# A change to a kernel

A Trainium2 kernel in raw Bass. Each change is traced through the code before it is run; then its result is given, and at the end why.

## The inputs

From the reference program:

~~~python
kernel_name = 'mk_flamingo_gated_d1_seqx_r4_c2dca7'
~~~

The reference program's inputs, by name, type and shape:

~~~text
x: float32 [32, 256, 256]
ctx_768: float32 [32, 77, 192]
g_xattn: float32 [1]
g_ffn: float32 [1]
L0_xattn_Wq: float32 [256, 512]
L0_xattn_Wk: float32 [192, 512]
L0_xattn_Wv: float32 [192, 512]
L0_xattn_Wout: float32 [512, 256]
L0_xattn_bout: float32 [256]
L0_ffn_Wg: float32 [16, 256]
L0_ffn_W1: float32 [16, 256, 256]
L0_ffn_W2: float32 [16, 128, 256]
L0_ffn_Ws1: float32 [256, 512]
L0_ffn_Ws2: float32 [256, 256]
~~~

## The kernel

This version passes the check below. Parts that the changes do not touch are left out, as marked.

~~~python
from contextlib import ExitStack
from itertools import islice
import concourse.bass as bass
from concourse import mybir
ALU = mybir.AluOpType
ACT = mybir.ActivationFunctionType
AX = mybir.AxisListType
F32 = mybir.dt.float32
F32R = mybir.dt.float32r
BF16 = mybir.dt.bfloat16
I32 = mybir.dt.int32
P = 128
B, N, D = 32, 256, 256
# ... lines 14 to 16 left out
E, HID = 16, 128
HS = 2 * HID
T = B * N
TILES = T // P
DC = D // P
GB = 4
GROUPS = B // GB
GK = GB * CK
HK = H * CK
HALF = HK // 2
CHOICES = 2
SLOT_TILES = TILES + E
PAIRS = SLOT_TILES // 2
ROW = 2 * D + 4
WHALF = DC * D + D
WROW = 2 * WHALF
FAR = 1 << 20
REGION = T + 2 * P
SLOT_ROWS = E // 2 * REGION
ROWS = SLOT_ROWS + P
LN_EPS = 1e-5
SCALE = DH ** -0.5
MPAR = DC * GB * HK
KP = 96
def wait(eng, sem, value):
    if not isinstance(value, int) or value > 0:
        eng.wait_ge(sem, value)
# ... lines 44 to 46 left out
    last = None
# ... lines 48 to 50 left out
        last = nc.tensor.matmul(out, ll, rh, start=False, stop=stop and n == len(pairs) - 1)
# ... lines 52 to 57 left out
def allocator(nc, ctx):
    def sb(name, shape, dt=F32):
        return ctx.enter_context(nc.sbuf_tensor(name, shape, dt))
    def ps(name, shape):
        return ctx.enter_context(nc.psum_tensor(name, shape, F32))
    def sem(name):
        return ctx.enter_context(nc.semaphore(name))
# ... lines 65 to 70 left out
def linked(eng, chain, before):
    step = [0]
    def link(ins):
        step[0] += 1
        ins.then_inc(chain, 1)
        eng.wait_ge(chain, before + step[0])
# ... lines 77 to 80 left out
    for _ in range(3):
# ... lines 82 to 105 left out
    sb, ps, sem = allocator(nc, ctx)
# ... lines 107 to 118 left out
    a.V = [sb(f"V_{s}", [KP, 4, 4, DH], F32R) for s in ("hi", "lo")]
# ... lines 120 to 131 left out
def load_group(sp, c, a, g):
    sp.dma_start(a.ctx_raw[:, 0, :], c.ctxT[0:P, bass.ds(g * GK, GK)]).then_inc(a.ctx_in, 16)
    for first in (0, CD - P):
        sp.dma_start(a.ctx_raw[first:first + CD - P, 1, :], c.ctxT[P:CD, bass.ds(g * GK, GK)]).then_inc(a.ctx_in, 16)
def load_x_side(sp, c, a, b, par):
    sp.dma_start(a.xT_raw[par][:, :, :],
                 c.xT[:, bass.ds(b * N, N)].rearrange("(c p) n -> p c n", p=P)).then_inc(a.xT_in[par], 16)
    sp.dma_start(a.ctxb_raw[par][:, 0, :], c.ctxT[0:P, bass.ds(b * CK, CK)]).then_inc(a.ctxb_in[par], 16)
    for first in (0, CD - P):
# ... lines 141 to 148 left out
def high(nc, out, source, done):
    nc.scalar.activation(out, source, ACT.Copy).then_inc(done, 1)
def low(nc, lo, hi, source, done):
    nc.vector.tensor_tensor(lo, source, f32(hi), ALU.subtract).then_inc(done, 1)
# ... lines 153 to 156 left out
def split_group(engine, eng, a, g):
    eng.wait_ge(a.ctx_hi, g + 1)
    engine.tensor_tensor(a.ctxM[1][:, :], a.ctx_raw[:, 0, :], f32(a.ctxM[0][:, 0, :]),
                            ALU.subtract).then_inc(a.ctx_first, 1)
    eng.wait_ge(a.ctx_first, g + 1)
    engine.tensor_tensor(a.ctxM[0][CD - P:P, 1, :], a.ctx_raw[CD - P:P, 1, :],
                            f32(a.ctxM[0][CD - P:P, 1, :]), ALU.subtract).then_inc(a.ctx_split, 1)
    eng.wait_ge(a.ctx_split, g + 1)
# ... lines 165 to 169 left out
def split_batch(nc, pool, a, b, par):
    pool.wait_ge(a.x_hi, 2 * b + 2)
    nc.gpsimd.tensor_tensor(a.xT[par][1][:, :, :], a.xT_raw[par][:, :, :], f32(a.xT[par][0][:, :, :]),
                            ALU.subtract).then_inc(a.x_split, 1)
    nc.gpsimd.tensor_tensor(a.ctxb[par][1][:, :], a.ctxb_raw[par][:, 0, :],
                            f32(a.ctxb[par][0][:, 0, :]), ALU.subtract).then_inc(a.cb_first, 1)
    pool.wait_ge(a.cb_first, b + 1)
    nc.gpsimd.tensor_tensor(a.ctxb[par][0][CD - P:P, 1, :], a.ctxb_raw[par][CD - P:P, 1, :],
                            f32(a.ctxb[par][0][CD - P:P, 1, :]), ALU.subtract).then_inc(a.cb_split, 1)
# ... lines 179 to 209 left out
def M_out(a, s, parity, cc, h):
    region = a.M[s][:, bass.ds(parity * MPAR + cc * GB * HK, GB * HK)]
# ... lines 212 to 222 left out
    for _ in range(count):
        nc.tensor.matmul(bank[:, 0:operand.shape[1]], c.ident[:, :], operand, start=True, stop=True)
def prepare(nc, c, a):
    XB = 2
    FIRST = 4 * GB
    with ExitStack() as ctx:
        sb, ps, sem = allocator(nc, ctx)
# ... lines 230 to 249 left out
        def head_rows(w, j, at=None):
            return w[half(j if at is None else at), :].rearrange("p (q j) d -> p q j d", j=2)[:, :, j, :]
        with nc.Block(no_gpsimd_drain=True) as block:
            @block.sync
            def _(sp):
# ... lines 255 to 263 left out
                sp.dma_start(gates[:, 0:1], c.g_xattn.broadcast_to((P, 1))).then_inc(gates_in, 16)
                sp.dma_start(gates[:, 1:2], c.g_ffn.broadcast_to((P, 1))).then_inc(gates_in, 16)
                sp.dma_start(c.bias[:, :], c.bout.broadcast_to((P, D))).then_inc(gates_in, 16)
# ... lines 267 to 273 left out
                for par in range(2):
                    at = (FIRST - 4 + 2 * par) * P
# ... lines 276 to 283 left out
            def _(pool):
                nc.gpsimd.memset(c.ident[:, :], 0.0).then_inc(ident_done, 1)
                pool.wait_ge(ident_done, 1)
                nc.gpsimd.affine_select(out=c.ident[:, :], in_=c.ident[:, :], compare_op=ALU.not_equal, fill=1.0,
                                        base=0, pattern=[[-1, P]], channel_multiplier=1).then_inc(ident_done, 1)
# ... lines 289 to 292 left out
                nc.gpsimd.memset(c.blank[:, 0:2 * D], 0.0).then_inc(c.blank_made, 1)
                nc.gpsimd.memset(c.blank[:, 2 * D:2 * D + 2].bitcast(I32), FAR).then_inc(c.blank_made, 1)
                nc.gpsimd.memset(c.blank[:, 2 * D + 2:], 0.0).then_inc(c.blank_made, 1)
# ... lines 296 to 303 left out
            def _(pe):
# ... lines 305 to 329 left out
            def _(act):
# ... lines 331 to 363 left out
            def _(v):
                v.wait_ge(wq_in, 16)
                nc.vector.tensor_reduce(qmean[:, :], wq_raw[:, :, :], AX.X, ALU.add).then_inc(qmean_done, 1)
                v.wait_ge(qmean_done, 1)
                nc.vector.tensor_scalar(qmean[:, :], qmean[:, :], 1.0 / D, None, ALU.mult).then_inc(qmean_scaled, 1)
                v.wait_ge(qmean_scaled, 1)
                for q in range(4):
                    nc.vector.tensor_scalar(wq_raw[:, q, :], wq_raw[:, q, :], qmean[:, q:q + 1], SCALE,
                                            ALU.subtract, ALU.mult).then_inc(centred, 1)
# ... lines 373 to 399 left out
                nc.vector.tensor_scalar(c.bias[:, :], c.bias[:, :], c.tanh_g[:, 0:1], None, ALU.mult)
# ... lines 401 to 403 left out
                nc.vector.tensor_scalar(wo_raw[:, :, :], wo_raw[:, :, :], c.tanh_g[:, 0:1], None,
                                        ALU.mult).then_inc(wo_scaled, 1)
# ... lines 406 to 410 left out
def attend(nc, c, a):
    with ExitStack() as ctx:
        sb, ps, sem = allocator(nc, ctx)
        ctxb, xT, x_tok, M, PT, V = a.ctxb, a.xT, a.x_tok, a.M, a.PT, a.V
# ... lines 415 to 440 left out
        def M_at(s, parity, cc, q, lo, size):
            return M[s][:, bass.ds(parity * MPAR + (cc * GB + q) * HK + lo, size)]
        def groups(eng, body):
            for g in range(GROUPS):
                body(g, g == 0, g == GROUPS - 1)
        def exists(g):
            return not isinstance(g, int) or g < GROUPS
        def makes_K(g, q):
            return exists(g + 1) and (q < GB - 1 or exists(g + 2))
        with nc.Block(no_gpsimd_drain=True) as block:
            @block.sync
            def _(sp):
                def store(b, par):
                    sp.wait_ge(x1_done, 2 * b + 2)
                    sp.dma_start(c.x1[bass.ds(b * N, N), :].rearrange("(i p) d -> p i d", p=P),
# ... lines 456 to 467 stand in the diff
                        if not (last and q >= GB - 2):
                            sp.wait_ge(a.x_split, b + 1)
                            sp.wait_ge(a.cb_split, b + 1)
                            load_x_side(sp, c, a, b + 2, par)
# ... lines 472 to 477 left out
                sp.wait_ge(c.blank_made, 3)
                blank_rows(c.rows1)
                blank_rows(c.rows0)
                store(B - 1, (B - 1) % 2)
            @block.gpsimd
            def _(pool):
                def norm(b, i):
                    pool.wait_ge(inv_done, 2 * b + i + 1)
                    pr = prob[i][:, :].rearrange("p (h k) -> p h k", h=H)
                    nc.gpsimd.tensor_tensor(pr, pr, row_sum[i][:, :].unsqueeze(2).broadcast_to((P, H, CK)),
                                            ALU.mult).then_inc(normed, 1)
                def body(g, first, last):
                    for q in range(GB):
# ... lines 491 to 498 left out
                        nc.gpsimd.tensor_tensor(xr, xr, c.bias[:, :].unsqueeze(1).broadcast_to((P, 2, D)),
                                                ALU.add).then_inc(biased, 1)
# ... lines 501 to 509 left out
                norm_of_stats(nc.gpsimd, linked(pool, rstd_chain, LN_AHEAD_STEPS * (GROUPS - 2)), c, 0, known2, var2[:, :], work2[:, :])
            @block.tensor
            def _(pe):
# ... lines 513 to 598 left out
            def _(act):
                def exponentials(b, i):
                    act.wait_ge(sub_done, 2 * b + i + 1)
                    nc.scalar.activation(prob[i][:, :], prob[i][:, :], ACT.Exp,
                                         scale=c.rstd1[:, bass.ds(2 * b + i, 1)]).then_inc(exp_done, 1)
# ... lines 604 to 660 left out
            def _(v):
                S = ps_s[:, :, 0:HALF].rearrange("p a (h k) -> p a h k", h=4)
                def subtract_max(b, i):
                    v.wait_ge(score_done, 2 * b + i + 1)
                    mx = row_max[i][:, :].rearrange("p (a h) -> p a h", a=2)
                    nc.vector.tensor_reduce(mx, S, AX.X, ALU.max).then_inc(max_done, 1)
                    v.wait_ge(max_done, 2 * b + i + 1)
                    wait(v, PT_done, 4 * b + 2 * i - 2)
                    nc.vector.tensor_tensor(prob[i][:, :].rearrange("p (a h k) -> p a h k", a=2, h=4), S,
                                            mx.unsqueeze(3).broadcast_to((P, 2, 4, CK)),
                                            ALU.subtract).then_inc(sub_done, 1)
                def sums(b, i):
                    v.wait_ge(exp_done, 2 * b + i + 1)
                    wait(v, normed, 2 * b + i - 1)
                    nc.vector.tensor_reduce(row_sum[i][:, :], prob[i][:, :].rearrange("p (h k) -> p h k", h=H),
                                            AX.X, ALU.add).then_inc(sum_done, 1)
# ... lines 677 to 681 left out
                def residual(b, b_half, par):
                    v.wait_ge(biased, b + 1)
                    wait(v, x1_out[par], 16 * b_half)
                    for i in range(2):
                        v.wait_ge(out_done, 2 * b + i + 1)
                        nc.vector.tensor_tensor(x1_tok[par][:, i, :], ps_o[i][:, 0:D], x_tok[par][:, i, :],
                                                ALU.add).then_inc(x1_done, 1)
                        v.wait_ge(x1_done, 2 * b + i + 1)
                        nc.vector.bn_stats(c.stats2[:, bass.ds((2 * b + i) * 6, 6)],
# ... lines 691 to 729 left out
def mix(nc, c):
    STEPS = TILES // 4
    NX = 5
    NW = 2
    K2 = CHOICES * E
    with ExitStack() as ctx:
        sb, ps, sem = allocator(nc, ctx)
# ... lines 737 to 740 left out
        wg_raw, wg = sb("wg_raw", [P, DC, E]), sb("wg", [P, DC, 2 * E], F32R)
        row = [sb(f"row{i}", [P, 4, ROW]) for i in range(NX)]
        spare = row[NX - 1][:, :, :].rearrange("p i d -> p (i d)")
        ws1_raw = spare[:, 0:DC * 2 * HS].rearrange("p (k h) -> p k h", k=DC)
        ws2_raw = spare[:, DC * 2 * HS:DC * 2 * HS + 2 * D].rearrange("p (k h) -> p k h", k=2)
        yT = [[sb(f"cyT{i}_{s}", [P, DC, 512], F32R) for s in ("hi", "lo")] for i in range(2)]
        a = [sb(f"ca{i}", [P, 512]) for i in range(2)]
        aT = [[sb(f"caT{i}_{s}", [P, 2, 512], F32R) for s in ("hi", "lo")] for i in range(2)]
        w_raw = [sb(f"w_raw{i}", [P, WHALF]) for i in range(NW)]
        after, ones = sb("after", [P, P], BF16), sb("ones", [P, P], BF16)
        keep, tile_start = sb("keep", [P, 4 * E]), sb("tile_start", [P, 1])
        start, reached, sign = sb("start", [P, K2]), sb("reached", [P, K2]), sb("sign", [P, K2])
        tokens = sb("tokens", [P, TILES], I32)
        logits, rest = sb("logits", [P, 4, E]), sb("rest", [P, 4, E])
        equal, order = sb("equal", [P, 4 * E]), sb("order", [P, 4 * E])
        top = [sb(f"top{k}", [P, 4]) for k in range(CHOICES)]
        mask = [sb(f"mask{i}", [P, 4, CHOICES, E], BF16) for i in range(2)]
        signed = [sb(f"signed{i}", [P, 4, CHOICES, E], BF16) for i in range(2)]
        gap, half, over = (sb(name, [P, 4, E + 1]) for name in ("gap", "half", "over"))
        total = sb("total", [P, 4])
        spot = sb("spot", [P, 4, K2])
        slot1 = sb("slot1", [P, TILES], I32)
# ... lines 763 to 768 stand in the diff
        ps_o = [ps(f"ps_co{i}", [P, 2, D]) for i in range(2)]
        ps_r = ps("ps_r", [P, 512])
        ps_l = ps_r[:, 0:4 * 2 * E].rearrange("p (t e) -> p t e", t=4)
        ps_before, ps_count = ps_r[:, 256:256 + 4 * K2], ps_r[:, 384:384 + K2]
        ps_table = ps_r[0:1, 0:2 * CHOICES * SLOT_TILES]
# ... lines 774 to 779 left out
        w_hi, w_lo = sem("expert_w_hi"), sem("expert_w_lo")
        y_ready, noted = sem("cy_ready"), sem("noted")
        yT_done, yT_hi, yT_lo = sem("cyT_done"), sem("cyT_hi"), sem("cyT_lo")
        g_done, u_done, silu_done, a_done = sem("g_done"), sem("u_done"), sem("csilu_done"), sem("ca_done")
# ... lines 784 to 790 stand in the diff
            return t[:, :].unsqueeze(2).broadcast_to((P, 4, n))
        def by_choice(t):
            return t[:, :].rearrange("p (k e) -> p k e", e=E)
        def tail_of(G):
            return row[G % NX][:, :, 2 * D:]
        with nc.Block(no_gpsimd_drain=True) as block:
            @block.sync
            def _(sp):
                def load_weights(e):
                    wait(sp, w_lo, e - NW + 1)
                    at, raw = raw_in[e % NW], w_raw[e % NW]
                    sp.dma_start(raw[:, 0:DC * D].rearrange("p (k h) -> p k h", k=DC),
                                 c.W1[e].rearrange("(k p) h -> p k h", p=P)).then_inc(at, 16)
                    sp.dma_start(raw[:, DC * D:WHALF], c.W2[e]).then_inc(at, 16)
                def load_rows(G):
                    u = G % NX
                    wait(sp, scattered[u], 64 * (G // NX))
                    sp.dma_start(row[u][:, :, 0:D], c.x1[G * 512:(G + 1) * 512, :].rearrange("(i p) d -> p i d", p=P)
# ... lines 809 to 821 left out
                sp.wait_ge(ws_lo, 2)
                load_rows(4)
                for G in range(STEPS):
                    if NX <= G + 3 < STEPS:
# ... lines 826 to 834 stand in the diff
                exact = dict(allow_small_or_imprecise_dtypes=True)
                steps = [0]
                def link(ins):
                    steps[0] += 1
                    ins.then_inc(consts, 1)
                    pool.wait_ge(consts, steps[0])
                link(g.memset(ones[:, :], 1.0))
                link(g.memset(after[:, :], 1.0))
                link(g.affine_select(out=after[:, :], in_=after[:, :], compare_op=ALU.is_gt, fill=0.0, base=0,
                                     pattern=[[1, P]], channel_multiplier=-1))
                link(g.memset(keep[:, :], 1.0))
                link(g.memset(by_tile(keep)[:, :, 0], 0.0))
                for regions in (start, reached):
                    link(g.iota(regions[:, :].rearrange("p (k e o) -> p k e o", k=CHOICES, o=2),
                                [[0, CHOICES], [REGION, E // 2], [REGION - 1, 2]], base=0, channel_multiplier=0,
                                **exact))
                link(g.iota(sign[:, :].rearrange("p (e o) -> p e o", o=2), [[0, K2 // 2], [-2, 2]], base=1,
                            channel_multiplier=0, **exact))
                link(g.iota(tokens[:, :], [[P, TILES]], base=0, channel_multiplier=1))
                pool.wait_ge(ws_hi, 1)
                g.tensor_tensor(ws1[1][:, :, :], ws1_raw, f32(ws1[0][:, :, :]), ALU.subtract).then_inc(ws_lo, 1)
                pool.wait_ge(ws_hi, 2)
                g.tensor_tensor(ws2[1][:, :, :], ws2_raw, f32(ws2[0][:, :, :]), ALU.subtract).then_inc(ws_lo, 1)
                link(g.iota(tile_start[:, :], [[0, 1]], base=0, channel_multiplier=P, **exact))
                link(g.memset(zeros[:, :], 0.0))
                def note(G):
                    wait(pool, scattered[G % NX], 64 * (G // NX))
                    g.tensor_copy(tail_of(G)[:, :, 0].bitcast(I32), tokens[:, 4 * G:4 * G + 4]).then_inc(noted, 1)
                def low_weights(e):
                    pool.wait_ge(w_hi, e + 1)
                    wait(pool, aT_lo, 2 * e)
                    g.tensor_tensor(c.w_split[:, e, 1, :], w_raw[e % NW][:, :], f32(c.w_split[:, e, 0, :]),
                                    ALU.subtract).then_inc(w_lo, 1)
                def scatter(G):
                    pool.wait_ge(noted, G + 1)
                    for i in range(4):
                        if i % 2 == 0:
                            pool.wait_ge(added, 2 * G + i // 2 + 1)
                        t = 4 * G + i
                        pool.indirect_dma_start(c.rows1, bass.IndirectOffsetOnAxis(slot1[:, t:t + 1], 0),
                                                row[G % NX][:, i, :], None).then_inc(scattered[G % NX], 16)
                for G in range(STEPS + 1):
# ... lines 877 to 882 stand in the diff
                    pool.wait_ge(scattered[u], 64 * len(range(u, STEPS, NX)))
                pool.wait_ge(w_lo, E)
                pool.wait_ge(consts, 11)
            @block.tensor
            def _(pe):
                def transpose_y(G):
                    pe.wait_ge(y_ready, G + 1)
                    wait(pe, yT_lo, 2 * G)
                    for k in range(DC):
                        for i in range(4):
                            last = nc.tensor.transpose(ps_y[k][:, i * P:(i + 1) * P],
                                                       row[G % NX][:, i, D + k * P:D + (k + 1) * P], c.ident[:, :])
                        last.then_inc(yT_done, 1)
                def score(G):
# ... lines 897 to 899 left out
                    for i in range(4):
                        token, out = slice(i * P, (i + 1) * P), ps_l[:, i, :]
                        for k in range(DC):
                            nc.tensor.matmul(out, hi[:, k, token], wg[:, k, :], start=k == 0, stop=False)
                            last = nc.tensor.matmul(out[:, 0:E], lo[:, k, token], wg[:, k, 0:E], start=False,
                                                    stop=k == DC - 1)
                    last.then_inc(l_done, 1)
                def hidden(G, n):
                    r = G % 2
                    for half_, first, done in ((0, HS + n * P, g_done), (1, n * P, u_done)):
# ... lines 910 to 913 left out
                        products(nc, ps_h[j % 3][:, :], [
                            (ws1[0][:, k, first:first + P], ws1[1][:, k, first:first + P],
                             yT[r][0][:, k, :], yT[r][1][:, k, :]) for k in range(DC)]).then_inc(done, 1)
                def rank(G):
# ... lines 918 to 920 left out
                    for d in range(1, 4):
                        nc.tensor.matmul(ps_before[:, d * K2:], ones[:, :], m[:, 0:(4 - d) * K2],
                                         start=False, stop=d == 3)
                    for t in range(4):
                        last = nc.tensor.matmul(ps_count, ones[:, :], m[:, t * K2:(t + 1) * K2],
# ... lines 926 to 957 left out
                pe.wait_ge(table_ready, 1)
                for n, column in enumerate((1, 0, 3, 2)):
                    last = nc.tensor.matmul(ps_table[:, n * SLOT_TILES:(n + 1) * SLOT_TILES],
                                            table[0:SLOT_TILES, column:column + 1], c.ident[0:SLOT_TILES, 0:SLOT_TILES],
                                            start=True, stop=True)
                last.then_inc(table_rows, 1)
                busy(nc, c, ps_h[0], c.stats2[:, :], 11)
            @block.scalar
            def _(act):
# ... lines 967 to 998 left out
                nc.scalar.activation(wg[:, :, 0:E], wg_raw[:, :, :], ACT.Copy).then_inc(wg_hi, 1)
# ... lines 1000 to 1019 left out
            def _(v):
                V = nc.vector
                steps = [0]
                def link(ins):
                    steps[0] += 1
                    ins.then_inc(chain, 1)
                    v.wait_ge(chain, steps[0])
                def low_yT(G):
                    for k in range(DC):
                        v.wait_ge(yT_hi, 2 * G + k + 1)
                        V.tensor_tensor(yT[G % 2][1][:, k, :], ps_y[k][:, :], f32(yT[G % 2][0][:, k, :]),
                                        ALU.subtract).then_inc(yT_lo, 1)
                def choose(G):
                    v.wait_ge(l_done, G + 1)
                    at = ps_l
                    link(V.tensor_copy(logits[:, :, :], at[:, :, 0:E]))
                    link(V.tensor_tensor(logits[:, :, :], at[:, :, E:], logits[:, :, :], ALU.add))
                    source = logits
                    for k in range(CHOICES):
                        link(V.tensor_reduce(top[k][:, :], source[:, :, :], AX.X, ALU.max))
                        link(V.tensor_tensor(by_tile(equal), source[:, :, :], per_tile(top[k], E), ALU.is_equal))
                        link(V.tensor_tensor_scan(order[:, :], keep[:, :], equal[:, :], 0.0, ALU.mult, ALU.add))
                        chosen = V.scalar_tensor_tensor(mask[G % 2][:, :, k, :], by_tile(order), 1.0, by_tile(equal),
                                                        ALU.is_equal, ALU.mult)
                        if k == 0:
                            link(chosen)
                            link(V.scalar_tensor_tensor(rest[:, :, :], mask[G % 2][:, :, 0, :], -3e38, logits[:, :, :],
                                                        ALU.mult, ALU.add))
# ... lines 1048 to 1050 left out
                    V.tensor_tensor(signed[G % 2][:, :, :, :].rearrange("p t k e -> p t (k e)"),
                                    mask[G % 2][:, :, :, :].rearrange("p t k e -> p t (k e)"),
                                    sign[:, :].unsqueeze(1).broadcast_to((P, 4, K2)), ALU.mult).then_inc(masked, 1)
                def gaps(G):
                    V.tensor_tensor(gap[:, :, 0:E], logits[:, :, :], per_tile(top[0], E), ALU.subtract
                                    ).then_inc(gap_ready, 1)
                    V.tensor_tensor(gap[:, :, E], top[1][:, :], top[0][:, :], ALU.subtract).then_inc(gap_ready, 1)
                def weigh(G):
                    v.wait_ge(tanh_done, G + 1)
                    link(V.tensor_scalar(over[:, :, :], half[:, :, :], -1.0, 1.0, ALU.mult, ALU.add))
                    link(V.reciprocal(over[:, :, :], over[:, :, :]))
                    link(V.scalar_tensor_tensor(over[:, :, :], half[:, :, :], 1.0, over[:, :, :], ALU.add, ALU.mult))
                    link(V.tensor_reduce(total[:, :], over[:, :, 0:E], AX.X, ALU.add))
                    link(V.reciprocal(total[:, :], total[:, :]))
                    tail = tail_of(G)
                    link(V.tensor_scalar(tail[:, :, 2], total[:, :], c.tanh_g[:, 1:2], None, ALU.mult))
                    V.tensor_tensor(tail[:, :, 3], over[:, :, E], tail[:, :, 2], ALU.mult)
                def place(G):
# ... lines 1069 to 1071 left out
                    link(V.tensor_tensor(spot[:, :, :], before, reached[:, :].unsqueeze(1).broadcast_to((P, 4, K2)),
                                         ALU.add))
                    V.tensor_tensor(reached[:, :], ps_count, reached[:, :], ALU.add).then_inc(counted, 1)
                    v.wait_ge(counted, G + 1)
                    link(V.tensor_tensor(spot[:, :, :], spot[:, :, :],
                                         mask[G % 2][:, :, :, :].rearrange("p t k e -> p t (k e)"), ALU.mult))
                    with nc.allow_low_precision(reason="one whole number, the other terms are zero"):
                        V.tensor_reduce(tail_of(G)[:, :, 1].bitcast(I32), spot[:, :, 0:E], AX.X, ALU.add
                                        ).then_inc(placed, 1)
                        V.tensor_reduce(slot1[:, 4 * G:4 * G + 4], spot[:, :, E:], AX.X, ALU.add
                                        ).then_inc(placed, 1)
                def low_aT(G, n):
                    v.wait_ge(aT_hi, 2 * G + n + 1)
                    V.tensor_tensor(aT[G % 2][1][:, n, :], a[n][:, :], f32(aT[G % 2][0][:, n, :]),
                                    ALU.subtract).then_inc(aT_lo, 1)
                def multiply(G, n):
                    j = 4 * G + 2 * n + 1
                    v.wait_ge(silu_done, 2 * G + n + 1)
                    v.wait_ge(u_done, 2 * G + n + 1)
                    V.tensor_tensor(a[n][:, :], ps_h[j % 3][:, :], a[n][:, :], ALU.mult).then_inc(a_done, 1)
                def add_x1(G):
                    for b in range(2):
# ... lines 1094 to 1105 stand in the diff
                    link(V.tensor_copy(padded[:, :], padded_i[:, :]))
                    for k in range(CHOICES):
                        mine = slice(k * E, (k + 1) * E)
                        link(V.tensor_tensor_scan(ends[:, mine], padded[:, mine], zeros[:, :], 0.0, ALU.add, ALU.add))
                    link(V.tensor_scalar(passed[:, :], ends[:, :], tile_start[:, 0:1], None, ALU.is_le))
                    link(V.tensor_reduce(table[:, 0:CHOICES], by_choice(passed), AX.X, ALU.add))
                    link(V.tensor_scalar(table[:, 0:CHOICES], table[:, 0:CHOICES], float(E - 1), float(WROW), ALU.min,
                                         ALU.mult))
                    link(V.scalar_tensor_tensor(at_row[:, :], padded[:, :], tile_start[:, 0:1], ends[:, :], ALU.add,
                                                ALU.subtract))
# ... lines 1116 to 1122 stand in the diff
                    link(V.tensor_reduce(table[:, CHOICES:], by_choice(at_row), AX.X, ALU.add))
# ... lines 1124 to 1129 stand in the diff
                v.wait_ge(consts, 9)
                low_yT(0)
                choose(0)
                gaps(0)
# ... lines 1134 to 1140 stand in the diff
                        multiply(G - 1, 1)
                        low_aT(G - 1, 0)
                        low_aT(G - 1, 1)
                    if G + 1 < STEPS:
# ... lines 1145 to 1157 left out
                v.wait_ge(consts, 11)
                tables()
                add_x1(STEPS - 1)
                rows_of_tables()
# ... lines 1162 to 1175 stand in the diff
    YROW, META_AT = D, 2 * D
    with ExitStack() as ctx:
        sb, ps, sem = allocator(nc, ctx)
        row = [sb(f"prow{i}", [P, 2, ROW]) for i in range(U)]
        yT = [[sb(f"eyT{i}_{s}", [P, DC, 2 * P], F32R) for s in ("hi", "lo")] for i in range(2)]
        silu = [sb(f"silu{i}", [P, 2, HID]) for i in range(2)]
        a = [sb(f"a{i}", [P, 2, HID]) for i in range(2)]
        aT = [[sb(f"aT{i}_{s}", [P, 2, P], F32R) for s in ("hi", "lo")] for i in range(2)]
        ps_y = [ps(f"ps_ey{i}", [P, DC, 2 * P]) for i in range(2)]
        ps_h = [ps(f"ps_h{i}", [P, 2, 2 * HID]) for i in range(2)]
        ps_a = [ps(f"ps_a{i}", [P, 2 * DC, P]) for i in range(2)]
# ... lines 1187 to 1193 stand in the diff
            sem("aT_done"), sem("aT_hi"), sem("aT_lo"), sem("z_done"), sem("final"))
        def rounds(eng, step, first, lag=0):
            last = first + ROUNDS
            for j in range(first, last):
                for u in range(U):
                    step(U * j + u, u, j)
            for u in range(lag):
                step(U * last + u, u, last)
        def inside(first):
            return lambda q: not isinstance(q, int) or U * first <= q < U * (first + ROUNDS)
        with nc.Block(no_gpsimd_drain=True) as block:
            @block.sync
            def _(sp):
                def load(dram, q):
                    u = q % U
                    wait(sp, scattered[u], 32 * (q // U))
                    with ExitStack() as registers:
                        held = [registers.enter_context(sp.register(f"rows_{q}_{i}")) for i in range(2)]
                        first = 2 * q
                        sp.load(held, c.rows_at[0:1, first:first + 2])
# ... lines 1214 to 1232 stand in the diff
                    for i in range(2):
                        target = row[u][:, i, META_AT + index:META_AT + index + 1].bitcast(I32)
                        pool.indirect_dma_start(
                            dram, bass.IndirectOffsetOnAxis(target, 0), row[u][:, i, 0:columns], None,
                            bounds_check=bound, oob_is_err=False).then_inc(scattered[u], 16)
                with pool.Fori(0, ROUNDS) as j:
                    for u in range(U):
                        send(U * j + u, u, c.rows0, ROW, 1, SLOT_ROWS - 1)
                with pool.Fori(ROUNDS, 2 * ROUNDS) as j:
                    for u in range(U):
                        send(U * j + u, u, c.out, D, 0, T - 1)
                for u in range(U):
                    pool.wait_ge(scattered[u], 64 * ROUNDS)
            @block.tensor
            def _(pe):
                def transpose_rows(q, u, j):
                    pe.wait_ge(row_in[u], 32 * (j + 1))
                    wait(pe, yT_lo, q - 1)
                    for i in range(2):
                        for k in range(DC):
                            last = nc.tensor.transpose(ps_y[u % 2][:, k, i * P:(i + 1) * P],
                                                       row[u][:, i, YROW + k * P:YROW + (k + 1) * P], c.ident[:, :])
                    last.then_inc(yT_done, 1)
                def split(at, first):
                    return (c.w_flat[:, bass.ds(at + first, D)], c.w_flat[:, bass.ds(at + (WHALF + first), D)])
                def hidden(q, p, at):
                    pe.wait_ge(yT_lo, q + 1)
                    wait(pe, a_done, q - 1)
                    for i in range(2):
                        token = slice(i * P, (i + 1) * P)
                        last = products(nc, ps_h[p][:, i, :], [
                            (yT[p][0][:, k, token], yT[p][1][:, k, token], *split(at[i], k * D)) for k in range(DC)])
                    last.then_inc(h_done, 1)
                def transpose_a(q, p):
                    pe.wait_ge(a_done, q + 1)
                    wait(pe, aT_lo, q - 1)
                    for i in range(2):
                        last = nc.tensor.transpose(ps_a[p][:, i, :], a[p][:, i, :], c.ident[:, :])
                    last.then_inc(aT_done, 1)
                def down(q, p, at):
                    pe.wait_ge(aT_lo, q + 1)
                    wait(pe, final, q - 1)
                    for i in range(2):
# ... lines 1276 to 1281 stand in the diff
                        c.weights_at[0:1, bass.ds(place, count)], engines=[mybir.EngineType.PE], min_val=0,
# ... lines 1283 to 1290 stand in the diff
                            known.clear()
                            if s == U * first:
                                load_weights_at(known, 2 * s, range(-1, U - 1))
                            elif exists(s):
                                load_weights_at(known, 2 * s - 4, range(-3, U - 1))
                            else:
                                load_weights_at(known, 2 * s - 4, range(-3, 1))
                        if exists(s):
                            transpose_rows(s, u, j)
                        if exists(s - 1):
# ... lines 1301 to 1306 stand in the diff
            @block.scalar
            def _(act):
                for first in (0, ROUNDS):
                    exists = inside(first)
# ... lines 1311 to 1323 left out
                            act.wait_ge(aT_done, q + 1)
                            wait(act, z_done, q - 1)
                            nc.scalar.activation(aT[p][0][:, :, :], ps_a[p][:, 0:2, :], ACT.Copy).then_inc(aT_hi, 1)
                    rounds(act, step, first, lag=2)
# ... lines 1328 to 1333 stand in the diff
                    def step(s, u, j):
                        if exists(s):
                            p = u % 2
# ... lines 1337 to 1342 stand in the diff
                            wait(v, aT_done, q - 1)
                            V.tensor_tensor(a[p][:, :, :], ps_h[p][:, :, 0:HID], silu[p][:, :, :],
                                            ALU.mult).then_inc(a_done, 1)
                        if exists(s - 2):
                            q, p = s - 2, u % 2
                            v.wait_ge(aT_hi, q + 1)
                            V.tensor_tensor(aT[p][1][:, :, :], ps_a[p][:, 0:2, :], f32(aT[p][0][:, :, :]),
                                            ALU.subtract).then_inc(aT_lo, 1)
                        if exists(s - 3):
                            q, p, b = s - 3, (u - 3) % 2, (u - 3) % U
                            v.wait_ge(z_done, q + 1)
                            for i in range(2):
                                last = V.scalar_tensor_tensor(row[b][:, i, 0:D], ps_z[p][:, i, :],
                                                              row[b][:, i, weight:weight + 1], row[b][:, i, 0:D],
                                                              ALU.mult, ALU.add)
                            last.then_inc(final, 1)
                    rounds(v, step, first, lag=3)
def flamingo(nc, x, xT, ctxT, g_xattn, g_ffn, WqT, Wk, Wv, Wout, bout, WgT, W1, W2, Ws1, Ws2, out, upto=9):
# ... lines 1361 to 1365 left out
    c.rows1 = nc.dram_tensor("rows1_scratch", (ROWS, ROW), F32, kind="Internal").ap()
    c.rows0 = nc.dram_tensor("rows0_scratch", (ROWS, ROW), F32, kind="Internal").ap()
    with ExitStack() as ctx:
        sb, _, sem = allocator(nc, ctx)
        c.ident = sb("ident", [P, P])
# ... lines 1371 to 1374 left out
        c.blank = sb("blank", [P, ROW])
        c.blank_made, c.blanked = sem("blank_made"), sem("blanked")
        with ExitStack() as attention:
            sb, _, _ = allocator(nc, attention)
# ... lines 1379 to 1385 left out
            prepare(nc, c, a)
            if upto >= 1:
                attend(nc, c, a)
        if upto < 2:
# ... lines 1390 to 1397 stand in the diff
        if upto >= 5:
            passes(nc, c)
_INS = ["x", "xT", "ctxT", "g_xattn", "g_ffn", "WqT", "Wk", "Wv", "Wout", "bout", "WgT", "W1", "W2", "Ws1", "Ws2"]
def kernel(**inputs):
# ... lines 1402 to 1433 left out
~~~

## The check

Each version is built for the chip and then run in the instruction-level simulator with its race detector on. The run must end, and the outputs must be finite and agree with the reference within bounds. A version can fail by a data race, a semaphore race, a deadlock, NaN or inf, wrong values, a read of memory that it has not written, or a refusal by the build. The simulator fills memory that was never written with NaN and refuses most reads of bytes that still belong to an earlier tile.

## Change 1, to the kernel above

~~~diff
--- before.py
+++ after.py
@@ -456,12 +456,20 @@
                                  x1_tok[par][:, :, :]).then_inc(x1_out[par], 16)
                 def blank_rows(dram):
                     sp.dma_start(dram[SLOT_ROWS:ROWS, :], c.blank[:, :]).then_inc(c.blanked, 16)
+                def blank_ends(region):
+                    for dram in (c.rows1, c.rows0):
+                        for at in (region * REGION, (region + 1) * REGION - P):
+                            sp.dma_start(dram[at:at + P, :], c.blank[:, :]).then_inc(c.blanked, 16)
                 def body(g, first, last):
                     for q in range(GB):
                         b, par, nxt = GB * g + q, q % 2, (q + 1) % 2
                         if exists(g + 2):
                             wait(sp, ahead_stats, 2 * (b - 1))
                             load_x_ahead(sp, c, a, b, par)
+                        else:
+                            if q == 0:
+                                sp.wait_ge(c.blank_made, 3)
+                            blank_ends(GB * (g - GROUPS + 2) + q)
                         if q == 0 and exists(g + 2):
                             sp.wait_ge(a.ctx_split, g + 2)
                             load_group(sp, c, a, g + 2)
@@ -763,6 +771,7 @@
         padded_i, padded, ends = sb("padded_i", [P, K2], I32), sb("padded", [P, K2]), sb("ends", [P, K2])
         zeros, passed = sb("zeros_e", [P, E]), sb("passed", [P, K2])
         back, at_row, current = sb("back", [P, K2]), sb("at_row", [P, K2]), sb("current", [P, K2])
+        last_at, drawn = sb("last_at", [P, K2]), sb("drawn", [P, K2])
         table = sb("table", [P, 2 * CHOICES])
         ps_y = [ps(f"ps_cy{i}", [P, 512]) for i in range(2)]
         ps_h = [ps(f"ps_ch{i}", [P, 512]) for i in range(3)]
@@ -784,7 +793,7 @@
         aT_hi, aT_lo, o_done, added = sem("caT_hi"), sem("caT_lo"), sem("co_done"), sem("added")
         l_done, masked, gap_ready, tanh_done = sem("l_done"), sem("masked"), sem("gap_ready"), sem("tanh_done2")
         ranked, counted, placed, chain = sem("ranked"), sem("counted"), sem("placed"), sem("chain")
-        table_ready, table_rows, tails_ready = sem("table_ready"), sem("table_rows"), sem("tails_ready")
+        table_ready, table_rows = sem("table_ready"), sem("table_rows")
         def by_tile(t):
             return t[:, :].rearrange("p (t e) -> p t e", t=4)
         def per_tile(t, n):
@@ -826,9 +835,6 @@
                         load_rows(G + 3)
                     if G + NW < STEPS:
                         load_weights(G + NW)
-                sp.wait_ge(c.blanked, 32)
-                sp.wait_ge(tails_ready, 1)
-                blank_tails(nc, sp, nc.sync, c, c.rows1, 1, range(E), c.blanked1)
             @block.gpsimd
             def _(pool):
                 g = nc.gpsimd
@@ -877,6 +883,8 @@
                     if G < STEPS:
                         note(G)
                         low_weights(G)
+                    if G == 1:
+                        pool.wait_ge(c.blanked, 16 * (CHOICES + 2 * E))
                     if G >= 1:
                         scatter(G - 1)
                 for u in range(NX):
@@ -1094,12 +1102,10 @@
                         v.wait_ge(o_done, 2 * G + b + 1)
                         base = row[G % NX][:, 2 * b:2 * b + 2, 0:D]
                         V.tensor_tensor(base, ps_o[b][:, :, :], base, ALU.add).then_inc(added, 1)
-                def tails():
-                    link(V.tensor_scalar(back[:, :], sign[:, :], (P - 1) / 2, -(P - 1) / 2, ALU.mult, ALU.add))
-                    V.tensor_tensor(c.tails[:, :], reached[0:1, :], back[0:1, :], ALU.add).then_inc(tails_ready, 1)
                 def tables():
                     link(V.tensor_tensor(padded[:, :], reached[:, :], start[:, :], ALU.subtract))
                     link(V.tensor_tensor(padded[:, :], padded[:, :], sign[:, :], ALU.mult))
+                    link(V.tensor_scalar(last_at[:, :], padded[:, :], float(P), 0.0, ALU.subtract, ALU.max))
                     link(V.tensor_scalar(padded_i[:, :], padded[:, :], float(P - 1), None, ALU.add))
                     link(V.tensor_scalar(padded_i[:, :], padded_i[:, :], 7, 7, ALU.logical_shift_right,
                                          ALU.logical_shift_left))
@@ -1116,7 +1122,12 @@
                     link(V.scalar_tensor_tensor(current[:, :], at_row[:, :], 0.0, passed[:, :], ALU.is_ge,
                                                 ALU.subtract))
                 def rows_of_tables():
-                    link(V.tensor_tensor(at_row[:, :], at_row[:, :], sign[:, :], ALU.mult))
+                    link(V.tensor_scalar(back[:, :], sign[:, :], (P - 1) / 2, -(P - 1) / 2, ALU.mult, ALU.add))
+                    link(V.tensor_tensor(last_at[:, :], at_row[:, :], last_at[:, :], ALU.min))
+                    link(V.tensor_tensor(drawn[:, :], at_row[:, :], last_at[:, :], ALU.subtract))
+                    link(V.tensor_tensor(drawn[:, :], drawn[:, :], sign[:, :], ALU.mult))
+                    link(V.tensor_tensor(drawn[:, :], drawn[:, :], current[:, :], ALU.mult))
+                    link(V.tensor_tensor(at_row[:, :], last_at[:, :], sign[:, :], ALU.mult))
                     link(V.tensor_tensor(at_row[:, :], at_row[:, :], start[:, :], ALU.add))
                     link(V.tensor_tensor(at_row[:, :], at_row[:, :], back[:, :], ALU.add))
                     link(V.tensor_tensor(at_row[:, :], at_row[:, :], current[:, :], ALU.mult))
@@ -1124,6 +1135,7 @@
                     V.scalar_tensor_tensor(table[:, CHOICES:], by_choice(passed)[:, :, E - 1], float(SLOT_ROWS),
                                            table[:, CHOICES:], ALU.mult, ALU.add).then_inc(table_ready, 1)
                     link(V.memset(c.weights_at[:, :], 0))
+                    V.tensor_reduce(c.drawn[:, :], by_choice(drawn), AX.X, ALU.add)
                 norm_of_stats(V, linked(v, chain2, 0), c, TILES - LATE_TILES, LATE_TILES, late_var[:, :], late_work[:, :])
                 v.wait_ge(wg_hi, 1)
                 V.tensor_tensor(wg[:, :, E:], wg_raw[:, :, :], f32(wg[:, :, 0:E]), ALU.subtract).then_inc(wg_ready, 1)
@@ -1134,7 +1146,6 @@
                 for G in range(STEPS):
                     if G == STEPS - 1:
                         place(G)
-                        tails()
                     if G == 1:
                         v.wait_ge(x1_stored, 1)
                     if G >= 1:
@@ -1162,14 +1173,6 @@
                 v.wait_ge(table_rows, 1)
                 V.tensor_copy(c.weights_at[:, 2:2 + CHOICES * SLOT_TILES], ps_table[:, 0:CHOICES * SLOT_TILES])
                 V.tensor_copy(c.rows_at[:, :], ps_table[:, CHOICES * SLOT_TILES:])
-def blank_tails(nc, eng, queue, c, dram, choice, experts, done):
-    for first in experts[::4]:
-        with ExitStack() as registers:
-            held = [registers.enter_context(eng.register(f"tail_{choice}_{first + i}")) for i in range(4)]
-            eng.load(held, c.tails[0:1, choice * E + first:choice * E + first + 4])
-            for register in held:
-                at = eng.snap(register, donate=True, min_val=0, max_val=SLOT_ROWS - P)
-                queue.dma_start(dram[bass.ds(at, P), :], c.blank[:, :]).then_inc(done, 16)
 def passes(nc, c):
     U = 10
     ROUNDS = PAIRS // U
@@ -1187,7 +1190,9 @@
         ps_z = [ps(f"ps_z{i}", [P, 2, D]) for i in range(2)]
         row_in = [sem(f"prow_in{i}") for i in range(U)]
         scattered = [sem(f"pscattered{i}") for i in range(U)]
-        go = sem("send_go")
+        go, drawn_ready, far_ready = sem("send_go"), sem("drawn_ready"), sem("far_ready")
+        lane, drawn, far = sb("lane", [P, 2]), sb("far_part", [P, CHOICES * SLOT_TILES]), sb("far", [P, CHOICES * SLOT_TILES])
+        lane_made, far_part = sem("lane_made"), sem("far_part")
         yT_done, yT_hi, yT_lo = sem("eyT_done"), sem("eyT_hi"), sem("eyT_lo")
         h_done, silu_done, a_done = sem("h_done"), sem("silu_done"), sem("a_done")
         aT_done, aT_hi, aT_lo, z_done, final = (
@@ -1214,19 +1219,16 @@
                         for i in range(2):
                             at = sp.snap(held[i], donate=True, min_val=0, max_val=ROWS - P)
                             sp.dma_start(row[u][:, i, :], dram[bass.ds(at, P), :]).then_inc(row_in[u], 16)
-                sp.wait_ge(c.blanked1, 16 * E)
                 for q in range(PAIRS):
                     load(c.rows1, q)
-                    first = (q - U) * 4 // 6
-                    if q >= U and (q - U) % 6 == 0 and first < E:
-                        blank_tails(nc, sp, nc.sync, c, c.rows0, 0, range(first, first + 4), c.blanked0)
                 for u in range(U):
                     sp.wait_ge(scattered[u], 32 * ROUNDS)
-                sp.wait_ge(c.blanked0, 16 * E)
                 for q in range(PAIRS, 2 * PAIRS):
                     load(c.rows0, q)
             @block.gpsimd
             def _(pool):
+                nc.gpsimd.iota(lane[:, :], [[-(P - 1), 2]], base=0, channel_multiplier=1,
+                               allow_small_or_imprecise_dtypes=True).then_inc(lane_made, 1)
                 def send(q, u, dram, columns, index, bound):
                     pool.wait_ge(final, q + 1)
                     pool.sem_inc(go, 1)
@@ -1276,6 +1278,13 @@
                         last = products(nc, ps_z[p][:, i, :], [
                             (aT[p][0][:, i, :], aT[p][1][:, i, :], *split(at[i], DC * D))])
                     last.then_inc(z_done, 1)
+                def spread_drawn():
+                    bank = ps_z[0][:, :, :].rearrange("p i d -> p (i d)")
+                    for n, choice in enumerate((1, 0)):
+                        last = nc.tensor.matmul(bank[:, n * SLOT_TILES:(n + 1) * SLOT_TILES],
+                                                c.drawn[0:SLOT_TILES, choice:choice + 1].broadcast_to((SLOT_TILES, P)),
+                                                c.ident[0:SLOT_TILES, 0:SLOT_TILES], start=True, stop=True)
+                    last.then_inc(drawn_ready, 1)
                 def load_weights_at(known, place, pairs):
                     count = 2 * len(pairs)
                     _, at = nc.values_load_multi_w_load_instructions(
@@ -1283,8 +1292,10 @@
                         max_val=(E - 1) * WROW, skip_runtime_bounds_check_because="the table is made of min(., E - 1)")
                     for n, u in enumerate(pairs):
                         known[u] = at[2 * n:2 * n + 2]
-                for first, idle in ((0, 4), (ROUNDS, 18)):
+                for first, idle in ((0, 2), (ROUNDS, 18)):
                     exists, known = inside(first), {}
+                    if first == 0:
+                        spread_drawn()
                     busy(nc, c, ps_h[0][:, :, :].rearrange("p i h -> p (i h)"), c.stats2[:, :], idle)
                     def step(s, u, j):
                         if u == 0:
@@ -1301,6 +1312,8 @@
                             hidden(s - 1, (u - 1) % 2, known[u - 1])
                         if exists(s - 2):
                             transpose_a(s - 2, u % 2)
+                        if s == 3:
+                            pe.wait_ge(far_ready, 1)
                         if exists(s - 3):
                             down(s - 3, (u - 3) % 2, known[u - 3])
                     rounds(pe, step, first, lag=3)
@@ -1328,6 +1341,20 @@
             @block.vector
             def _(v):
                 V = nc.vector
+                def find_far():
+                    v.wait_ge(lane_made, 1)
+                    v.wait_ge(drawn_ready, 1)
+                    bank = ps_z[0][:, :, :].rearrange("p i d -> p (i d)")[:, 0:CHOICES * SLOT_TILES]
+                    V.tensor_scalar(drawn[:, :], bank, lane[:, 1:2], None, ALU.is_lt).then_inc(far_part, 1)
+                    v.wait_ge(far_part, 1)
+                    V.scalar_tensor_tensor(drawn[:, :], bank, lane[:, 0:1], drawn[:, :], ALU.is_gt, ALU.add
+                                           ).then_inc(far_part, 1)
+                    v.wait_ge(far_part, 2)
+                    V.tensor_scalar(far[:, :], drawn[:, :], float(FAR), None, ALU.mult).then_inc(far_ready, 1)
+                    v.wait_ge(far_ready, 1)
+                def drop_drawn(q):
+                    target = row[q % U][:, :, META_AT + choice].bitcast(I32)
+                    V.tensor_tensor(target, target, far[:, 2 * q:2 * q + 2], ALU.max)
                 for first, choice in ((0, 1), (ROUNDS, 0)):
                     exists = inside(first)
                     weight = META_AT + 2 + choice
@@ -1337,6 +1364,9 @@
                             v.wait_ge(yT_hi, s + 1)
                             V.tensor_tensor(yT[p][1][:, :, :], ps_y[p][:, :, :], f32(yT[p][0][:, :, :]),
                                             ALU.subtract).then_inc(yT_lo, 1)
+                            if s == 0:
+                                find_far()
+                            drop_drawn(s)
                         if exists(s - 1):
                             q, p = s - 1, (u - 1) % 2
                             v.wait_ge(silu_done, q + 1)
@@ -1390,8 +1420,8 @@
             return
         sb, _, sem = allocator(nc, ctx)
         c.weights_at = sb("weights_at", [1, 2 + CHOICES * SLOT_TILES + 6], I32)
-        c.rows_at, c.tails = sb("rows_at", [1, CHOICES * SLOT_TILES], I32), sb("tails", [1, CHOICES * E], I32)
-        c.blanked1, c.blanked0 = sem("blanked1"), sem("blanked0")
+        c.rows_at = sb("rows_at", [1, CHOICES * SLOT_TILES], I32)
+        c.drawn = sb("drawn_rows", [P, CHOICES])
         c.w_flat = sb("w_flat", [P, E * WROW], F32R)
         c.w_split = c.w_flat[:, :].rearrange("p (e s w) -> p e s w", e=E, s=2)
         mix(nc, c)
~~~

### Trace

1. The hunks in order.
 - attend/SP: adds `blank_ends(region)`, four DMAs of `c.blank` into `rows1`/`rows0`, each adding 16 to `c.blanked`, in an `else` of `exists(g + 2)`.
 - mix buffers: `last_at`, `drawn`, each [P, 32]. Semaphore `tails_ready` goes.
 - mix/SP: the waits on `blanked` and `tails_ready` and the `blank_tails` call go.
 - mix/Pool: wait `blanked >= 16 * (CHOICES + 2 * E)` at G == 1.
 - mix/Vector: `tails()` goes; `last_at`, `back`, `drawn`, `c.drawn` are computed.
 - `blank_tails` goes.
 - passes: `lane`, `drawn` (named `far_part`), `far`, four semaphores; SP waits on `blanked1`/`blanked0` go.
 - Pool iota into `lane`; PE `spread_drawn` into `ps_z[0]`, a wait on `far_ready` at s == 3, and idle 4 becomes 2.
 - Vector: `find_far` and `drop_drawn`. flamingo: `c.tails` goes and `c.drawn` comes.

2. Blank count. GROUPS = 8, so `exists(g + 2)` is false for g = 6 and 7. `GB * (g - GROUPS + 2) + q` gives 0..3 at g = 6 and 4..7 at g = 7, which is the E // 2 = 8 regions. That makes 8 * 4 = 32 DMAs, and `blank_rows` adds 2. The total is 34 * 16 = 544. The Pool wait is 16 * (2 + 32) = 544. It is the full count, so the partial-count danger that the Trainium skill describes in its DMA page (several DMAs in flight on one semaphore) does not arise. The source is ready: `sp.wait_ge(c.blank_made, 3)` stands at q == 0.

3. Blanks against scatters in DRAM. Can a late blank overwrite a scattered row? The first scatter into `rows1` is `scatter(0)` at G == 1, directly after the 544 wait on the same Pool stream. `rows0` is first scattered in passes, by the same Pool. Closed for both tensors. Nothing that Pool does before the wait (`note`, `low_weights`) is needed by the blanks, so the wait cannot cycle.

4. Are all rows that a tile reads written? REGION = 8192 + 256 = 8448. Even experts grow upward from the region's start, odd ones downward from its end. `last_at = max(count - 128, 0)`.
 - Count 200: offsets are min(0, 72) = 0 and min(128, 72) = 72, rows 0..127 and 72..199, all scattered.
 - Count 50: offset 0, rows 0..127, of which 50..127 are blank from `blank_ends`.
 - Odd, count 50: `start` = region + 8447, `back` = -127, so the read starts at region + 8320 = (region + 1) * REGION - P, the other blanked block.
 - Can the partner's rows enter it? Two experts hold at most 8192 tokens together, leaving 256 rows, so a short expert's 128 block stays clear.
 - Count 0: padded is 0 and `current` is 1 - 1 = 0, so no tile.
 Tiles past the end take SLOT_ROWS, blanked by `blank_rows`. Removing the tail blanks leaves no unwritten read.

5. Order inside the tables. `last_at` reads `padded` while it still holds the count; the rounded value comes later by `tensor_copy(padded, padded_i)`. All are under `link`. `back` was made in `tails()` and is now made first in `rows_of_tables`, before its one printed reader. `current` is made from the unclipped `at_row` in `tables`. `drawn = at_row - min(at_row, last_at)` is taken before `at_row` is overwritten. For count 200, tile 1, it is 128 - 72 = 56, the repeated rows. `link` numbers itself by `steps`, so dropping `tails` shifts no constant in the printed lines.

6. `c.drawn`. The reduce turns [P, 2, 16] into [P, 2] in fp32, after linked writes. It carries no increment; who orders it before PE reads it in passes? It stands before the Vector copies into `weights_at` and `rows_at`, which passes also reads across the block boundary; Vector is strict FIFO by the Trainium skill's TensorE page. Those copies rely on the block's closing synchronisation, and the reduce is earlier on that queue, so it is covered by whatever covers them. All 128 partitions are written, so the 80-row matmul meets no NaN.

7. `spread_drawn`. lhsT is [80, 128] with step 0, rhs the identity [80, 80], both fp32 from partition 0. Output m, n is drawn[n], at most 128 in size. Two groups lie in columns 0..79 and 80..159 of one 2 KiB bank, each with `start=True`. The second clears written-bits only, not data, and the first is a finished single matmul. Values stand. The column order (1, 0) equals that of `rows_at`. A step-0 free dimension is an element step after dim 0, which the partition rule permits.

8. `ps_z[0]` against `down(0)`. PE first writes it again at s == 3, and `pe.wait_ge(far_ready, 1)` stands before. `far_ready` comes from the third Vector operation, issued after `far_part` reached 2, so both PSUM reads are complete. `busy` uses `ps_h[0]`, another bank. Does this deadlock? Vector does `find_far` at s == 0 after incrementing `yT_lo`. It needs `lane_made` (first Pool instruction) and `drawn_ready` (issued before PE's steps). PE at s = 1 and 2 needs `yT_lo` and `a_done`, which come after `find_far` without needing s == 3. No cycle.

9. The lane tests. iota gives lane 0 = p and lane 1 = p - 127. Even expert, d = 56: `bank > p` marks p = 0..55. Odd, d = -56: `-56 < p - 127` marks p = 72..127, the highest lanes, which are the rows nearest the region end and hence repeated. d = 0 marks none. A blank row holds FAR already and max keeps it. `scalar_tensor_tensor` has one PSUM tensor input only, `bank`; its other tensor is SBUF. Same-engine dependencies are waited at `far_part` 1, 2 and `far_ready` 1.

10. `drop_drawn`. Pass 1 has choice 1 and `send` index 1; pass 2 has 0 and 0, so the right column is changed. q runs 0..79 and columns end at 160, the width of `far`. Column 2q matches `first = 2 * q` in the SP load. The int32 target and fp32 far go through fp32: 1048576 and indices below 67584 are exact. FAR exceeds both bounds, with `oob_is_err=False`. Is the row loaded? PE waits for `row_in` before transposing, and the printed Vector wait on `yT_hi` follows that transpose through ScalarE (its lines are left out). Is the write complete before the send? `final` for q is raised by a later Vector instruction on the FIFO queue three steps on, and Pool waits `final >= q + 1`. Vector's `final` operations touch columns 0:D and the weight, not this column.

11. The removed SP waits. Blanks of both tensors are complete by the mix Pool wait. Before reading `rows0`, SP still waits `scattered[u] >= 32 * ROUNDS` = 128 for ten slots: pass 1 adds 32 per use over 4 rounds. Dropped rows took the same out-of-bounds route as blank rows did before, so the counts hold.

12. Space and names. Growth is 256 bytes in mix plus 8 for `c.drawn`, less 128 for `tails`; passes adds about 1.3 KB where the 41 KB of mix rows is replaced by 41 KB of its own and the other mix buffers are gone. One tensor and one semaphore both carry the name `far_part`; they come from different calls, and the Trainium skill does not say whether that matters. This is a remaining risk, as is the mixed-dtype max.

13. Weighing. No fault was followed to a failure. The riskiest new access is the Vector read of `ps_z[0]` beside PE's `down(0)`, closed by `pe.wait_ge(far_ready, 1)` at s == 3. The next is overlapping tiles sending a row twice, closed by the lane tests and the max with FAR. The forecast is a pass, with the shared name and the builder's operand rules as residual doubt.

Verdict before the run: it passes the check (chance of passing: 82 in 100).

### Result

The version passed the check. It also gave the right result on a Trainium2 chip.

## Why change 1 passed

A near version failed with a data race:

~~~text
RaceCondition: Single-core race (core 0)
WRITE(rows0_scratch) without proper synchronization with prior op WRITE(rows0_scratch) that updates pscattered1 to 16, but this WRITE only waited on pscattered1 >= 0. Both are SDMA packets (numbered per (queue, engine) ring, over the whole run, in the order their producers registered them): prior is packet #66 on SWDGE queue 0 (qPoolDynamic) engine 1; current is packet #67 on SWDGE queue 0 (qPoolDynamic) engine 0: different SDMA engines of one queue, and nothing but a waited semaphore orders packets across engines. Remedy: wait the earlier DMA's semaphore before issuing the later one, or keep  [cut]
[cut]
~~~

From that version to this one (the hunks that bear on the fault; 5 others are left out):

~~~diff
--- before.py
+++ after.py
@@ -1124,6 +1124,9 @@
                 def rows_of_tables():
                     link(V.tensor_scalar(back[:, :], sign[:, :], (P - 1) / 2, -(P - 1) / 2, ALU.mult, ALU.add))
-                    link(V.tensor_tensor(at_row[:, :], at_row[:, :], last_at[:, :], ALU.min))
-                    link(V.tensor_tensor(at_row[:, :], at_row[:, :], sign[:, :], ALU.mult))
+                    link(V.tensor_tensor(last_at[:, :], at_row[:, :], last_at[:, :], ALU.min))
+                    link(V.tensor_tensor(drawn[:, :], at_row[:, :], last_at[:, :], ALU.subtract))
+                    link(V.tensor_tensor(drawn[:, :], drawn[:, :], sign[:, :], ALU.mult))
+                    link(V.tensor_tensor(drawn[:, :], drawn[:, :], current[:, :], ALU.mult))
+                    link(V.tensor_tensor(at_row[:, :], last_at[:, :], sign[:, :], ALU.mult))
                     link(V.tensor_tensor(at_row[:, :], at_row[:, :], start[:, :], ALU.add))
                     link(V.tensor_tensor(at_row[:, :], at_row[:, :], back[:, :], ALU.add))
@@ -1133,4 +1136,5 @@
                                            table[:, CHOICES:], ALU.mult, ALU.add).then_inc(table_ready, 1)
                     link(V.memset(c.weights_at[:, :], 0))
+                    V.tensor_reduce(c.drawn[:, :], by_choice(drawn), AX.X, ALU.add)
                 norm_of_stats(V, linked(v, chain2, 0), c, TILES - LATE_TILES, LATE_TILES, late_var[:, :], late_work[:, :])
                 v.wait_ge(wg_hi, 1)
@@ -1222,4 +1228,6 @@
             @block.gpsimd
             def _(pool):
+                nc.gpsimd.iota(lane[:, :], [[-(P - 1), 2]], base=0, channel_multiplier=1,
+                               allow_small_or_imprecise_dtypes=True).then_inc(lane_made, 1)
                 def send(q, u, dram, columns, index, bound):
                     pool.wait_ge(final, q + 1)
@@ -1271,4 +1279,11 @@
                             (aT[p][0][:, i, :], aT[p][1][:, i, :], *split(at[i], DC * D))])
                     last.then_inc(z_done, 1)
+                def spread_drawn():
+                    bank = ps_z[0][:, :, :].rearrange("p i d -> p (i d)")
+                    for n, choice in enumerate((1, 0)):
+                        last = nc.tensor.matmul(bank[:, n * SLOT_TILES:(n + 1) * SLOT_TILES],
+                                                c.drawn[0:SLOT_TILES, choice:choice + 1].broadcast_to((SLOT_TILES, P)),
+                                                c.ident[0:SLOT_TILES, 0:SLOT_TILES], start=True, stop=True)
+                    last.then_inc(drawn_ready, 1)
                 def load_weights_at(known, place, pairs):
                     count = 2 * len(pairs)
@@ -1323,4 +1342,18 @@
             def _(v):
                 V = nc.vector
+                def find_far():
+                    v.wait_ge(lane_made, 1)
+                    v.wait_ge(drawn_ready, 1)
+                    bank = ps_z[0][:, :, :].rearrange("p i d -> p (i d)")[:, 0:CHOICES * SLOT_TILES]
+                    V.tensor_scalar(drawn[:, :], bank, lane[:, 1:2], None, ALU.is_lt).then_inc(far_part, 1)
+                    v.wait_ge(far_part, 1)
+                    V.scalar_tensor_tensor(drawn[:, :], bank, lane[:, 0:1], drawn[:, :], ALU.is_gt, ALU.add
+                                           ).then_inc(far_part, 1)
+                    v.wait_ge(far_part, 2)
+                    V.tensor_scalar(far[:, :], drawn[:, :], float(FAR), None, ALU.mult).then_inc(far_ready, 1)
+                    v.wait_ge(far_ready, 1)
+                def drop_drawn(q):
+                    target = row[q % U][:, :, META_AT + choice].bitcast(I32)
+                    V.tensor_tensor(target, target, far[:, 2 * q:2 * q + 2], ALU.max)
                 for first, choice in ((0, 1), (ROUNDS, 0)):
                     exists = inside(first)
@@ -1332,4 +1365,7 @@
                             V.tensor_tensor(yT[p][1][:, :, :], ps_y[p][:, :, :], f32(yT[p][0][:, :, :]),
                                             ALU.subtract).then_inc(yT_lo, 1)
+                            if s == 0:
+                                find_far()
+                            drop_drawn(s)
                         if exists(s - 1):
                             q, p = s - 1, (u - 1) % 2
~~~

The easiest place to break is the scatter in passes, because last tiles now overlap their neighbours. With a count of 200, `last_at` is 72. Tile 0 reads rows 0..127 and tile 1 reads 72..199, so rows 72..127 are loaded twice with the same target index. `send` issues both tiles of a pair with no wait between them, and other pairs may be in flight too.

The near version clipped `at_row` but had no `drawn`, `far` or `drop_drawn`. Its message reports exactly this: two writes of `rows0_scratch`, the earlier one taking `pscattered1` to 16 and the later one waiting only for 0. The pair is likely the two indirect DMAs of one `send` on slot 1; the message does not name the instructions. Its rule is that only a waited semaphore orders packets on different SDMA engines, which agrees with the Trainium skill's DMA page.

Here the repeated lanes are found (0..55 for an even expert, 72..127 for an odd one). Then `V.tensor_tensor(target, target, far[:, 2 * q:2 * q + 2], ALU.max)` raises their index to FAR = 1048576, above both bounds. With `oob_is_err=False` those rows are not sent, so each real row is written once. The later `final` increment on the Vector queue, which Pool waits for, puts the change before the send.

The trace in hindsight. The forecast was right. Step 9 decided it: the lane tests mark exactly the repeated rows, and step 10 carries them past the bounds. Step 13 ranked that risk second, behind the reuse of `ps_z[0]`, though it is the one that the near version's run shows.

Step 8 is false in saying that `yT_lo` and `a_done` at s = 1 and 2 "come after `find_far`". `hidden(0)` at s = 1 waits for `yT_lo` 1, which is incremented before `find_far`; the wait for 2, at s = 2, comes after it. The absence of a cycle stands.

The pass settles step 12's doubts for the simulator and build: the name `far_part` shared by a tensor and a semaphore, and the max of int32 with fp32. The chip's right result supports both there. Step 10's link from `row_in` to `yT_hi` partly rests on left-out ScalarE lines.

To carry over. When padded tiles are replaced by tiles clipped to overlap their neighbour, check that each row read twice is scattered only once, by working out the repeated lanes for both growth directions and following the masked index to the bounds check.
